# A change to a kernel

A Trainium2 kernel in raw Bass. Each change is traced through the code before it is run; then its result is given, and at the end why.

## The inputs

From the reference program:

~~~python
kernel_name = 'mk_decoder_postln_d2_seqx_r8_b56c59'
~~~

The reference program's inputs, by name, type and shape:

~~~text
x: float32 [16, 64, 128]
ctx_1024: float32 [16, 64, 128]
mask_Bx1x1xS2_ik0: int32 [16, 1, 1, 64]
L0_attn_wq: float32 [128, 128]
L0_attn_bq: float32 [128]
L0_attn_wk: float32 [128, 128]
L0_attn_bk: float32 [128]
L0_attn_wv: float32 [128, 128]
L0_attn_bv: float32 [128]
L0_attn_wp: float32 [128, 128]
L0_attn_bp: float32 [128]
L0_xattn_Wq: float32 [128, 128]
L0_xattn_bq: float32 [128]
L0_xattn_Wk: float32 [128, 128]
L0_xattn_bk: float32 [128]
L0_xattn_Wv: float32 [128, 128]
L0_xattn_bv: float32 [128]
L0_xattn_Wo: float32 [128, 128]
L0_xattn_bo: float32 [128]
L0_ffn_gate_w: float32 [8, 128]
L0_ffn_wg: float32 [8, 512, 128]
L0_ffn_wu: float32 [8, 512, 128]
L0_ffn_wd: float32 [8, 128, 512]
L1_attn_W_qkv: float32 [128, 3072]
L1_attn_W_out: float32 [1024, 128]
L1_xattn_Wq: float32 [128, 128]
L1_xattn_Wk: float32 [128, 128]
L1_xattn_Wv: float32 [128, 128]
L1_xattn_Wo: float32 [128, 128]
L1_ffn_W_fc: float32 [512, 128]
L1_ffn_ln_w: float32 [512]
L1_ffn_ln_b: float32 [512]
L1_ffn_W_proj: float32 [128, 512]
~~~

## The kernel

This version passes the check below. Parts that the changes do not touch are left out, as marked.

~~~python
from contextlib import ExitStack
import numpy as np
import concourse.bass as bass
from concourse import mybir
F32 = mybir.dt.float32
BF16 = mybir.dt.bfloat16
I32 = mybir.dt.int32
U32 = mybir.dt.uint32
ALU = mybir.AluOpType
ACT = mybir.ActivationFunctionType
AX = mybir.AxisListType
P = 128
BATCH, SEQ = 16, 64
NT = BATCH * SEQ // P
HEADS = 16
DH = 8
DW = 64
PAIRS = HEADS // 2
EXPERTS, INNER = 8, 512
# ... lines 20 to 25 left out
BLOCKS = (2 * BATCH * SEQ + 8 * (P - 1)) // P
# ... lines 27 to 29 left out
def bf16_parts(value):
    parts, rest = [], np.float32(value)
    for _ in range(3):
        bits = np.array(rest, np.float32).view(np.uint32)
        part = np.array(bits & np.uint32(0xFFFF0000), np.uint32).view(np.float32)
# ... lines 35 to 49 left out
    for col, fill in ((C_FILL0, -1e9), (C_FILL1, -1e12)):
        for j, part in enumerate(bf16_parts(fill * np.sqrt(DH))):
# ... lines 52 to 62 left out
def decoder_kernel(nc, A, out):
    with ExitStack() as ctx:
        def sb(name, shape, dt=F32):
            return ctx.enter_context(nc.sbuf_tensor(name, shape, dt))
        def sem(name):
            return ctx.enter_context(nc.semaphore(name))
        running = {}
        class Mark:
            def __init__(self, name, total=0):
                if name not in running:
                    running[name] = [sem(name), 0]
                self.sem, self.base = running[name]
                running[name][1] += total
            def at(self, n):
                return self.sem, self.base + n
# ... lines 78 to 82 left out
        PS = ctx.enter_context(nc.psum_tensor("banks", [P, 8, BANK], F32))
        B_S, B_PT, B_Y, B_OX, B_K, B_Q = 0, 2, 4, 5, 6, 7
        cst = sb("cst", [P, C_END])
        X = sb("X", [P, NT, P])
        XR = sb("XR", [P, NT, P])
        XT = sb("XT", [P, NT * P])
# ... lines 89 to 91 left out
        PT = sb("PT", [P, 2, PAIRS, P])
# ... lines 93 to 139 left out
        before = sb("before", [P, NT + 1, EXPERTS], BF16)
# ... lines 141 to 153 left out
        routed = nc.dram_tensor("routed_rows", (ROWS, P), F32, kind="Internal").ap()
        ident = cst[:, C_ID:C_ID + P]
        def region(start, size, pattern=None, **k):
            v = U[:, start:start + size]
            return v.rearrange(pattern, **k) if pattern else v
        RAWW = region(0, 1536, "p (w f) -> p w f", w=12)
        CTXR = region(1536, 1024, "p (t f) -> p t f", t=NT)
        mki = region(2560, 1024).bitcast(I32).rearrange("p (t k) -> p t k", t=NT)
        mri = U[0:6, 3584:4096].bitcast(I32).rearrange("p (t k) -> p t k", t=NT)
        RAW = region(4096, 6144, "p (n w i) -> p n w i", n=4, w=3)
        SG = PR[:, 0, :].rearrange("p (k t) -> p k t", k=2)
        HF = PR[:, 1, :].rearrange("p (k t) -> p k t", k=2)
        HT = PT[:, 1].rearrange("p r q -> p (r q)").rearrange("p (n c t) -> p n c t", n=2, c=CH)
        LB = PT[:, 0, 0:4]
# ... lines 168 to 174 stand in the diff
        FH = region(0, 1024, "p (n i) -> p n i", n=2)
        FN = region(1024, 1024, "p (n i) -> p n i", n=2)
        FT = region(2048, 1024, "p (n c t) -> p n c t", n=2, c=CH)
        s_id = sem("identity_loaded")
        s_cst = sem("cst_loaded")
# ... lines 180 to 185 left out
        s_raw = [sem("expert_weights_loaded_%d" % n) for n in range(4)]
# ... lines 187 to 195 left out
        s_z = sem("blocks_zeroed")
        s_tern = sem("ternary_weights_made")
        s_out = sem("output_stored")
        s_rt = sem("routing_constants_made")
        s_zt = sem("zero_tile_made")
# ... lines 201 to 206 stand in the diff
                  "L0_xattn_Wq", "L0_xattn_Wk", "L0_xattn_Wv", "L0_xattn_Wo",
                  "L1_xattn_Wq", "L1_xattn_Wk", "L1_xattn_Wv", "L1_xattn_Wo"]
        block = ctx.enter_context(nc.Block())
        class Transposes:
            def __init__(self, name, groups, banks):
                self.groups, self.banks = groups, banks
                self.mm, self.copied = sem(name + "_transposed"), [sem(name + "_copied_act"), sem(name + "_copied_dve")]
            def pe(self, pe, some=None):
                for g in some or range(len(self.groups)):
# ... lines 216 to 221 left out
                    bank = self.banks[g % len(self.banks)]
                    for n, (src, k) in enumerate(blocks):
                        m = pe.transpose(PS[:, bank, n * P:n * P + k], src, ident[0:k, 0:k])
                    m.then_inc(self.mm, 1)
            def copies(self, eng, part, some=None):
                for g in some or range(len(self.groups)):
                    if g % 2 != part:
                        continue
                    _, blocks, dst = self.groups[g]
                    eng.wait_ge(self.mm, g + 1)
                    src = PS[:, self.banks[g % len(self.banks)], 0:sum(k for _, k in blocks)]
                    if part == 0:
                        eng.activation(dst, src, ACT.Copy).then_inc(self.copied[0], 1)
                    else:
                        eng.tensor_copy(dst, src).then_inc(self.copied[1], 1)
            def done(self, eng, n=None):
                n = len(self.groups) if n is None else n
                eng.wait_ge(self.copied[0], (n + 1) // 2)
                if n > 1:
                    eng.wait_ge(self.copied[1], n // 2)
        def x_group(g):
            return ([(s_id, 16), (s_x[g], 16)], [(X[:, 4 * g + j, :], P) for j in range(4)], XT[:, BANK * g:BANK * (g + 1)])
# ... lines 244 to 253 left out
        class Norm:
            def __init__(self, name):
# ... lines 256 to 260 left out
                self.ln = Mark("normed", NT)
# ... lines 262 to 272 left out
            def apply(self, dve, i, src):
                dve.wait_ge(*self.rstd.at(i + 1))
                dve.tensor_scalar(X[:, i, :], src, mv[:, i % 2, 0:1], rstd[:, i % 2, :],
                                  ALU.subtract, ALU.mult).then_inc(self.ln.sem, 1)
                dve.wait_ge(*self.ln.at(i + 1))
        class Stage:
# ... lines 279 to 297 stand in the diff
                pe.transpose(PS[:, B_OX, 2 * P:3 * P], X[:, i, :], ident).then_inc(self.norm.xmm.sem, 1)
            def x_act(self, act, job):
                i = job.i
                act.wait_ge(*self.norm.xmm.at(i + 1))
                act.activation(XT[:, i * P:(i + 1) * P], PS[:, B_OX, 2 * P:3 * P], ACT.Copy).then_inc(self.norm.xev.sem, 1)
            def r_dve(self, dve, job):
                i = job.i
                dve.wait_ge(*self.o_mm.at(i + 1))
                res = X
                if self.row is not None:
                    res = XR
                    dve.wait_ge(*self.res.at(i + 1))
                dve.tensor_tensor(R[:, i % 2, :], PS[:, B_OX, P:2 * P], res[:, i, :], ALU.add).then_inc(self.norm.r.sem, 1)
# ... lines 311 to 316 left out
            def max_dve(self, dve, job):
                i, n = job.i, job.n
                dve.wait_ge(*self.s_mm.at(i + 1))
                s = PS[:, B_S:B_S + 2, :].rearrange("q g (h k) -> q (g h) k", k=SEQ)
                dve.tensor_reduce(mx[:, n % 2, :], s, AX.X, ALU.max).then_inc(self.max.sem, 1)
                dve.wait_ge(*self.max.at(i + 1))
                if job.ago(2):
                    dve.wait_ge(*job.ago(2).p_used())
                if self.wide:
                    o = PR[:, n % 2, :].rearrange("q (u a k) -> q a u k", a=2, k=SEQ)
                    dve.tensor_tensor(o, s.rearrange("q (a u) k -> q a u k", a=2),
                                      bc(mx[:, n % 2, :].rearrange("q (a u) -> q a u", a=2), 3, SEQ),
                                      ALU.subtract).then_inc(self.sub.sem, 1)
                else:
                    dve.tensor_tensor(PR[:, n % 2, :].rearrange("q (h k) -> q h k", k=SEQ), s,
                                      bc(mx[:, n % 2, :], 2, SEQ), ALU.subtract).then_inc(self.sub.sem, 1)
            def exp_act(self, act, job):
                act.wait_ge(*self.sub.at(job.i + 1))
                p = PR[:, job.n % 2, :]
                act.activation(p, p, ACT.Exp, scale=self.scale).then_inc(self.exp.sem, 1)
            def t_pe(self, pe, job):
                i, n = job.i, job.n
                pe.wait_ge(*(self.share if self.wide else self.exp).at(i + 1))
                for m in range(2):
                    if job.before:
                        pe.wait_ge(*job.before.pt_read(m))
# ... lines 343 to 345 left out
            def pt_act(self, act, job):
                i, n = job.i, job.n
                if job.ago(2):
                    act.wait_ge(*job.ago(2).pt_used())
                for m in range(2):
                    act.wait_ge(*self.t_mm.at(2 * i + m + 1))
                    act.activation(PT[:, n % 2, 4 * m:4 * m + 4, :].rearrange("p r q -> p (r q)"),
                                   PS[:, B_PT + m, :], ACT.Copy).then_inc(self.pt.sem, 1)
            def p_used(self, i):
                return self.t_mm.at(2 * i + 2)
            def pt_read(self, i, m):
                return self.pt.at(2 * i + m + 1)
            def s_read(self, i):
                return self.sub.at(i + 1)
        class Narrow(Stage):
            def __init__(self, name, w, src, rope=False, bias=None, fill=None, row=None, next_row=None):
                self.w, self.src, self.rope, self.bias, self.fill = w, src, rope, bias, fill
# ... lines 363 to 369 left out
                self.max, self.sub, self.exp = Mark("row_max_made", NT), Mark("max_subtracted", NT), Mark("exponentials_made", NT)
                self.t_mm, self.pt, self.pv = Mark("p_transposed", 2 * NT), Mark("pT_copied", 2 * NT), Mark("v_weighed", NT)
                self.rec, self.yn, self.y_mm = Mark("reciprocals_made", NT), Mark("y_normalized", NT), Mark("y_transposed", NT)
                self.yt, self.o_mm = Mark("yT_copied", NT), Mark("y_projected", NT)
                self.norm = Norm(name)
                self.norm.xr = Mark("bias_added", NT if next_row is not None else 0)
# ... lines 376 to 379 left out
            def qk_read(self, i):
                return [(self.tmpk if self.rope else self.k_ready).at(i + 1), (self.tmpq if self.rope else self.q_ready).at(i + 1)]
            def qk_pe(self, pe, job):
                i = job.i
                if self.input is not None:
                    pe.wait_ge(*self.input.xev.at(i + 1))
# ... lines 386 to 394 stand in the diff
            def v_pe(self, pe, job):
                i = job.i
                if job.ago(3):
                    pe.wait_ge(*job.ago(3).y_read())
                if job.before and not job.before.stage.wide:
                    for s in job.before.v_read():
                        pe.wait_ge(*s)
                for b in range(2):
                    for a in range(2):
                        m = pe.matmul(PS[64 * a:64 * a + 64, B_Y, 384 + 64 * b:448 + 64 * b],
                                      self.src[:, SEQ * (2 * i + b):SEQ * (2 * i + b + 1)],
                                      WT[:, self.w + 2, :].rearrange("f (r a d) -> f a r d", a=2, d=DH)[:, a],
                                      start=True, stop=True)
                m.then_inc(self.v_mm.sem, 1)
            def s_pe(self, pe, job):
                i, n = job.i, job.n
# ... lines 411 to 416 stand in the diff
                    for g in range(2):
                        f = slice(64 * g, 64 * g + 64)
                        pe.matmul(PS[q, B_S + g, :], QS[f, n % 3, q], KB[f, n % 2, b].rearrange("p h k -> p (h k)"),
                                  start=True, stop=False)
                for g in range(2):
                    o = PS[:, B_S + g, :].rearrange("q (h k) -> q h k", h=8)
                    if self.fill is None:
                        m = pe.matmul(o, idb[:, :], bc(caus[:, :], 1, 8), start=False, stop=True)
                    else:
                        m = pe.matmul(o, fills[:, self.fill, :], bc(mrb[:, i, :], 1, 8), start=False, stop=True)
                m.then_inc(self.s_mm.sem, 1)
            def va_pe(self, pe, job):
                i, n = job.i, job.n
                pe.wait_ge(*self.pt.at(2 * i + 2))
                pe.wait_ge(*self.v_ready.at(i + 1))
                if job.after2:
                    for s in job.after2.v_read():
                        pe.wait_ge(*s)
                if job.before:
                    pe.wait_ge(*job.before.y_read())
                w = 2 * (DH + 1)
                for r in range(PAIRS):
                    for b in range(2):
                        m = pe.matmul(PS[64 * b:64 * b + 64, B_Y, w * r:w * (r + 1)], PT[:, n % 2, r, 64 * b:64 * b + 64],
                                      VB[:, n % 3, r, b].rearrange("p a e -> p (a e)"), start=True, stop=True)
                m.then_inc(self.pv.sem, 1)
            def v_read(self, i):
                return [self.v_ready.at(i + 1)]
            def y_pe(self, pe, job):
                i, n = job.i, job.n
                pe.wait_ge(*self.yn.at(i + 1))
                if job.ago(2):
# ... lines 449 to 456 stand in the diff
                pe.matmul(PS[:, B_OX, P:2 * P], yT[:, job.n % 2, :], WT[:, self.w + 3, :],
                          start=True, stop=True).then_inc(self.o_mm.sem, 1)
            def qk_act(self, act, job):
                i, n, ab = job.i, job.n, self.bias
                if ab == 1 and i == 0:
                    act.wait_ge(s_b[1], 16 * NB)
                if self.rope:
                    for qk, bank, s, d in ((1, B_K, self.k_mm, self.tmpk), (0, B_Q, self.q_mm, self.tmpq)):
# ... lines 465 to 468 left out
                        act.activation(TMP[:, n % 2, 2 * (1 - qk):2 * (1 - qk) + 2, :].rearrange("p b k -> p (b k)"),
                                       PS[:, bank, 0:P], ACT.Identity, bias=qkb[:, ab, qk:qk + 1]).then_inc(d.sem, 1)
                    return
                act.wait_ge(*self.q_mm.at(i + 1))
                if job.ago(3):
                    act.wait_ge(*job.ago(3).stage.s_mm.at(job.ago(3).i + 1))
                if ab is None:
# ... lines 476 to 479 left out
            def v_act(self, act, job):
                i, n = job.i, job.n
                act.wait_ge(*self.v_mm.at(i + 1))
                act.wait_ge(s_z, 5)
                if job.ago(3):
                    act.wait_ge(*job.ago(3).pt_used())
                for a in range(2):
                    rows = slice(64 * a, 64 * a + 64)
                    m = act.activation(VB[rows, n % 3, :, :, a, 0:DH].rearrange("p r b d -> p b r d"),
                                       PS[rows, B_Y, 384:512].rearrange("p (b r d) -> p b r d", b=2, d=DH), ACT.Copy)
                m.then_inc(self.v_ready.sem, 1)
            def y_act(self, act, job):
                i, n = job.i, job.n
                act.wait_ge(*self.y_mm.at(i + 1))
                if i >= 2:
                    act.wait_ge(*self.o_mm.at(i - 1))
# ... lines 496 to 500 left out
            def qk_dve(self, dve, job):
# ... lines 502 to 524 left out
                if job.ago(2):
                    dve.wait_ge(*job.ago(2).kt_used())
# ... lines 527 to 529 left out
                else:
                    m = dve.scalar_tensor_tensor(kt, PS[:, B_K, 0:P], qkb[:, ab, 1:2], mk[:, i, :], ALU.add, ALU.mult)
# ... lines 532 to 534 left out
            def y_dve(self, dve, job):
                i, n = job.i, job.n
                dve.wait_ge(*self.pv.at(i + 1))
                y = PS[:, B_Y, 0:(DH + 1) * HEADS].rearrange("q (h e) -> q h e", e=DH + 1)
# ... lines 539 to 544 left out
            def blocks_pool(self, pool, job):
                i, n = job.i, job.n
                pool.wait_ge(*self.k_ready.at(i + 1))
                if job.ago(2):
                    pool.wait_ge(*job.ago(2).kb_used())
                for b in range(2):
                    pool.tensor_tensor(KB[:, n % 2, b], bc(KT[:, n % 2, b, :], 1, 8),
                                       bc(cst[:, C_HEAD:C_HEAD + 8], 2, SEQ), ALU.mult).then_inc(self.kb.sem, 1)
            def kb_used(self, i):
                return self.s_mm.at(i + 1)
            def cos_pool(self, pool, job):
                if self.rope:
# ... lines 557 to 560 left out
                    pool.tensor_tensor(TC[:, n % 2], TMP[:, n % 2], bc(cst[:, C_COS:C_COS + SEQ], 1, 4), ALU.mult)\
                        .then_inc(self.cosd.sem, 1)
                    pool.tensor_tensor(XR[:, i, :], X[:, i, :], rowb[:, 0, :], ALU.add).then_inc(self.res.sem, 1)
            def bias_pool(self, pool, job):
                if self.next_row is not None:
                    i = job.i
                    if i == 0 and self.next_row == 2:
                        pool.wait_ge(*fc.bias.at(1))
                    elif i == 0:
# ... lines 570 to 576 stand in the diff
                self.scale, self.row = float(DW) ** -0.5, None
                self.f_mm, self.f_act, self.f_dve = Mark("wide_projected"), Mark("wide_copied_act"), Mark("wide_copied_dve")
                self.s_mm = Mark("scored", NT)
                self.max, self.sub, self.exp = Mark("row_max_made", NT), Mark("max_subtracted", NT), Mark("exponentials_made", NT)
# ... lines 581 to 616 stand in the diff
                return B_K + f % 2
            def weights_pe(self, pe):
                for g in range(2):
                    for k in range(4):
                        m = pe.transpose(PS[:, g, P * k:P * (k + 1)], WQKV[:, 2, P * (4 * g + k):P * (4 * g + k + 1)], ident)
                    m.then_inc(self.wv_mm.sem, 1)
            def products_pe(self, pe):
# ... lines 624 to 626 left out
                for g in range(2):
                    for k in range(4):
                        for a in range(2):
                            rows, u = slice(64 * a, 64 * a + 64), 4 * g + k
                            m = pe.matmul(PS[:, 2 - 2 * g + a, P * k:P * (k + 1)], WVT[rows, u, :], WOUT[rows, u, :],
                                          start=True, stop=True)
                    m.then_inc(self.vo_mm.sem, 1)
            def weights_copy(self, eng, part):
                eng.wait_ge(*self.wv_mm.at(part + 1))
                self.copy(eng, part, WVT[:, 4 * part:4 * part + 4, :].rearrange("p u f -> p (u f)"), PS[:, part, :])\
                    .then_inc(self.wv_cp[part].sem, 1)
            def products_copy(self, eng, part):
                for g in range(2):
                    eng.wait_ge(*self.vo_mm.at(g + 1))
                    self.copy(eng, part, WVO[:, part, 4 * g:4 * g + 4, :].rearrange("p u f -> p (u f)"), PS[:, 2 - 2 * g + part, :])\
                        .then_inc(self.vo_cp[part].sem, 1)
            def qkw_pe(self, pe, job):
# ... lines 644 to 647 left out
                        pe.wait_ge(*c.at(2))
                for f in range(4):
                    bank = self.fill(pe, self.qk_fill(i) + f)
                    for k in range(4):
                        u = 4 * (f % 2) + k
# ... lines 653 to 676 stand in the diff
                        for b in range(2):
                            m = pe.matmul(PS[64 * b:64 * b + 64, B_S + a, SEQ * u:SEQ * (u + 1)],
# ... lines 679 to 698 stand in the diff
                i, n = job.i, job.n
                if i >= 2:
                    eng.wait_ge(*self.s_mm.at(i - 1))
                for k in range(4):
                    f = self.qk_fill(i) + k
# ... lines 704 to 719 stand in the diff
                pool.wait_ge(*self.rec.at(i + 1))
                p = PR[:, n % 2, :].rearrange("q (h k) -> q h k", k=SEQ)
                pool.tensor_tensor(p, p, bc(rs[:, n % 2, :], 2, SEQ), ALU.mult).then_inc(self.share.sem, 1)
            def sum_dve(self, dve, job):
                i, n = job.i, job.n
                dve.wait_ge(*self.exp.at(i + 1))
                s = PR[:, n % 2, :].rearrange("q (h k) -> q h k", k=SEQ)
                dve.tensor_reduce(mx[:, n % 2, :], s, AX.X, ALU.add).then_inc(self.sum.sem, 1)
# ... lines 728 to 731 left out
        class Ternary(Stage):
            def __init__(self, name):
# ... lines 734 to 741 left out
                self.t_mm, self.ht, self.o_mm = Mark("hidden_transposed"), Mark("hiddenT_copied"), Mark("ternary_projected")
                self.norm = Norm(name)
            def s_read(self, i):
                return self.gelu.at(i + 1)
            def magnitudes(self, dve):
                dve.wait_ge(s_fc, 64)
                for n in range(2):
                    dve.tensor_reduce(gam[:, n:n + 1], FCW[:, n].rearrange("p c f -> p (c f)"), AX.X, ALU.add,
# ... lines 750 to 786 left out
            def s_pe(self, pe, job):
# ... lines 788 to 791 left out
                if i < 2:
                    pe.wait_ge(*job.ago(i + 1).s_read())
# ... lines 794 to 799 left out
            def pt_act(self, act, job):
# ... lines 801 to 803 left out
            def exp_act(self, act, job):
# ... lines 805 to 808 left out
                act.activation(FH[:, i % 2, :], PS[:, B_S + i % 2, :], ACT.Gelu).then_inc(self.gelu.sem, 1)
# ... lines 810 to 829 left out
            def va_pe(self, pe, job):
                i = job.i
                pe.wait_ge(*self.n.at(i + 1))
                if i >= 2:
                    pe.wait_ge(*self.ht.at(i - 1))
                else:
                    pe.wait_ge(*job.ago(i + 1).pt_read(i))
                for c in range(CH):
                    m = pe.transpose(PS[:, B_PT + i % 2, P * c:P * (c + 1)], FN[:, i % 2, P * c:P * (c + 1)], ident)
                m.then_inc(self.t_mm.sem, 1)
            def ya_act(self, act, job):
                i = job.i
                act.wait_ge(*self.t_mm.at(i + 1))
                if i >= 2:
                    act.wait_ge(*self.o_mm.at(i - 1))
                act.activation(FT[:, i % 2].rearrange("p c t -> p (c t)"), PS[:, B_PT + i % 2, :], ACT.Copy).then_inc(self.ht.sem, 1)
            def o_pe(self, pe, job):
                i = job.i
                pe.wait_ge(*self.ht.at(i + 1))
                if job.before:
                    pe.wait_ge(*job.before.r_read())
                if job.ago(2) and job.ago(2).stage is not self:
                    pe.wait_ge(*job.ago(2).x_read())
                for c in range(CH):
                    m = pe.matmul(PS[:, B_OX, P:2 * P], FT[:, i % 2, c, :], FCT[:, 1, c, :], start=(c == 0), stop=(c == CH - 1))
                m.then_inc(self.o_mm.sem, 1)
            def x_pe(self, pe, job):
                pass
            def x_act(self, act, job):
                pass
        class Tile:
            def __init__(self, stage, i, n, stream):
                self.stage, self.i, self.n, self.stream = stage, i, n, stream
            def ago(self, k):
                return self.stream[self.n - k] if self.n >= k else None
            @property
            def before(self):
                return self.ago(1)
            @property
            def after(self):
                return self.stream[self.n + 1] if self.n + 1 < len(self.stream) else None
            @property
            def after2_any(self):
                return self.stream[self.n + 2] if self.n + 2 < len(self.stream) else None
            @property
            def after2(self):
                t = self.after2_any
                return t if t and not isinstance(t.stage, Ternary) and not t.stage.wide else None
# ... lines 878 to 883 left out
            def s_read(self):
                return self.stage.s_read(self.i)
            def y_read(self):
                return self.stage.y_read(self.i)
            def v_read(self):
                return self.stage.v_read(self.i)
# ... lines 890 to 893 left out
            def x_read(self):
                return self.stage.norm.xev.at(self.i + 1)
            def r_read(self):
                return self.stage.norm.r.at(self.i + 1)
        def stream_of(*stages):
            tiles = []
            for st in stages:
                for i in range(NT):
                    tiles.append(Tile(st, i, len(tiles), tiles))
            return tiles
        DEPTH = 6
# ... lines 905 to 912 stand in the diff
            for j in range(len(tiles) + DEPTH):
                a = at(tiles, j - 2)
                if a:
                    a.stage.s_pe(pe, a)
                y = at(tiles, j - 5)
                if y:
                    y.stage.y_pe(pe, y)
                b = at(tiles, j - 1)
                if b:
                    b.stage.qkw_pe(pe, b)
                b = at(tiles, j)
                after_v = a and a.stage.wide
                if b and not after_v:
                    b.stage.qk_pe(pe, b)
                if a:
                    a.stage.v_pe(pe, a)
                extra(pe, j, False)
                t, v = at(tiles, j - 3), at(tiles, j - 4)
                if v and v.stage.wide:
                    v.stage.va_pe(pe, v)
                if t:
                    t.stage.t_pe(pe, t)
                if v:
                    v.stage.ty_pe(pe, v)
                first_v = v and not v.stage.wide and y and y.stage.wide
                if first_v:
                    v.stage.va_pe(pe, v)
                if y:
                    y.stage.o_pe(pe, y)
                if v and not first_v and not v.stage.wide:
                    v.stage.va_pe(pe, v)
# ... lines 944 to 947 left out
                x = turned(tiles, j)
# ... lines 949 to 951 left out
        def stream_act(act, tiles, extra):
            for j in range(len(tiles) + DEPTH):
                y = at(tiles, j - 5)
                if y:
                    y.stage.y_act(act, y)
                b, q, v = at(tiles, j), at(tiles, j - 1), at(tiles, j - 2)
                if q:
                    q.stage.qkw_copies(act, 0, q)
                after_v = v and v.stage.wide
# ... lines 961 to 973 stand in the diff
                if w:
                    w.stage.ya_act(act, w)
                if v and not hidden:
                    v.stage.exp_act(act, v)
                if b and after_v:
                    b.stage.qk_act(act, b)
                x = turned(tiles, j)
                if x:
                    x.stage.x_act(act, x)
                extra(act, j, True)
        def stream_dve(dve, tiles, extra):
            for j in range(len(tiles) + DEPTH):
                y = at(tiles, j - 5)
                if y:
                    y.stage.y_dve(dve, y)
                t, x = at(tiles, j - 3), turned(tiles, j)
# ... lines 990 to 994 left out
                if t and not hidden:
                    t.stage.sum_dve(dve, t)
                v = at(tiles, j - 2)
                if v:
                    v.stage.max_dve(dve, v)
# ... lines 1000 to 1007 stand in the diff
                    w.stage.ya_dve(dve, w)
                r = summed(tiles, j)
                if r:
                    r.stage.r_dve(dve, r)
                if hidden:
# ... lines 1013 to 1016 left out
        def stream_pool(pool, tiles, extra):
            for j in range(len(tiles) + DEPTH):
                t = at(tiles, j - 3)
                if t:
                    t.stage.shares_pool(pool, t)
                b = at(tiles, j - 1)
                if b:
                    b.stage.blocks_pool(pool, b)
                b = at(tiles, j)
# ... lines 1026 to 1029 left out
                r = summed(tiles, j)
                if r:
                    r.stage.rsqrt_pool(pool, r)
                x = turned(tiles, j)
# ... lines 1034 to 1038 left out
        class Routed:
# ... lines 1040 to 1057 left out
            def weights_pe(self, pe, g):
                e, w = g // 3, g % 3
                if w == 0:
                    pe.wait_ge(s_raw[e % 4], 48 * (e // 4 + 1))
# ... lines 1062 to 1065 left out
                else:
                    pe.wait_ge(*pre[-1].s_read())
# ... lines 1068 to 1089 left out
            def choose(self, dve, k):
# ... lines 1091 to 1105 left out
                for t in range(lo, hi):
# ... lines 1107 to 1110 left out
                    dve.tensor_tensor(before[:, t + 1, :], before[:, t, :], chosen[:, t, :], ALU.add).then_inc(self.bef.sem, 1)
            def rank_bank(self, k):
                return B_K if k == len(GROUPS) - 1 else B_Q
            def rank_pe(self, pe, k):
# ... lines 1115 to 1120 left out
                bank = self.rank_bank(k)
# ... lines 1122 to 1129 left out
            def place(self, dve, k):
# ... lines 1131 to 1138 left out
                dve.tensor_reduce(posf[:, lo:hi, :], pm[:, 0:n], AX.X, ALU.add).then_inc(self.posf.sem, 1)
# ... lines 1140 to 1149 left out
            def map_dve(self, dve):
# ... lines 1151 to 1161 left out
                dve.tensor_reduce(count, full, AX.X, ALU.add).then_inc(mark.sem, 1)
# ... lines 1163 to 1166 left out
                dve.tensor_reduce(end, upto, AX.X, ALU.add).then_inc(mark.sem, 1)
# ... lines 1168 to 1170 left out
                dve.tensor_reduce(which, past[:, :, 0:7], AX.X, ALU.add).then_inc(mark.sem, 1)
# ... lines 1172 to 1175 left out
                dve.tensor_reduce(skip, past, AX.X, ALU.add).then_inc(mark.sem, 1)
# ... lines 1177 to 1187 left out
            def rows_sp(self, sp):
                sp.wait_ge(*self.map.at(12))
# ... lines 1190 to 1192 left out
                sp.wait_ge(s_sc, 16 * 2 * NT)
                def load(j):
                    if j >= 4:
                        sp.wait_ge(*self.xt_mm.at(j - 3))
                    sp.dma_start(XG[:, j % 4, :], routed[bass.ds(at[j], P), :]).then_inc(s_xg[j % 4], 16)
                for j in range(4):
                    load(j)
                for j in range(BLOCKS):
                    if j + 4 < BLOCKS:
                        load(j + 4)
                    sp.wait_ge(*self.ycp.at(j + 1))
                    sp.dma_start(routed[bass.ds(at[j], P), :], YS[:, j % 3, :]).then_inc(s_ys[j % 3], 16)
            def block_pe(self, pe, j):
                pe.wait_ge(s_xg[j % 4], 16 * (j // 4 + 1))
# ... lines 1207 to 1259 left out
            def pe(self, pe):
# ... lines 1261 to 1288 left out
                pe.wait_ge(*self.silu.at(BLOCKS))
                wide.weights_pe(pe)
                pe.wait_ge(*self.xgt.at(BLOCKS))
                fct.pe(pe, [0])
                pe.wait_ge(*self.ycp.at(BLOCKS))
                fct.pe(pe, [1])
                pe.wait_ge(*self.mul.at(BLOCKS))
# ... lines 1296 to 1345 left out
            def pool(self, pool):
                self.scatter(pool, len(GROUPS) - 1)
                pool.wait_ge(s_xg[0], 16)
# ... lines 1349 to 1351 left out
                for k in range(3):
                    pool.wait_ge(s_ys[k], 16 * len(range(k, BLOCKS, 3)))
# ... lines 1354 to 1387 left out
            def apply(self, dve, t):
                norm = self.norm
                dve.wait_ge(*norm.rstd.at(t + 1))
                dve.tensor_scalar(X[:, t, :], R[:, t % 2, :], mv8[:, t, 0:1], rstd8[:, t, :],
                                  ALU.subtract, ALU.mult).then_inc(norm.ln.sem, 1)
            def x_pe(self, pe, t):
                norm = self.norm
                pe.wait_ge(*norm.ln.at(t + 1))
                if t >= 1:
                    pe.wait_ge(*norm.xev.at(t))
                pe.transpose(PS[:, B_OX, 2 * P:3 * P], X[:, t, :], ident).then_inc(norm.xmm.sem, 1)
            def x_act(self, act, t):
                norm = self.norm
                act.wait_ge(*norm.xmm.at(t + 1))
                act.activation(XT[:, t * P:(t + 1) * P], PS[:, B_OX, 2 * P:3 * P], ACT.Copy).then_inc(norm.xev.sem, 1)
# ... lines 1403 to 1406 left out
        moe = Routed(a1.norm)
        wide = Wide("wide")
        wide.input = moe.norm
# ... lines 1410 to 1471 left out
        def post_pe(pe, j, late):
            for t in TURNED.get((j, late), ()):
                moe.x_pe(pe, t)
            if j == 4 and not late:
                pe.wait_ge(*moe.norm.xev.at(NT))
# ... lines 1477 to 1487 left out
        def load_biases(eng, b):
            w, o = (("L0_attn_b", "p"), ("L0_xattn_b", "o"))[b]
            for n, x in enumerate("qk"):
                eng.dma_start(qkb[:, b, n:n + 1], A[w + x].rearrange("(p o) -> p o", o=1)).then_inc(s_b[b], 16)
            eng.dma_start(bvc[:, b:b + 1], A[w + "v"].rearrange("(p o) -> p o", o=1)).then_inc(s_b[b], 16)
            eng.dma_start(rowb[:, b, :], A[w + o].partition_broadcast(P)).then_inc(s_b[b], 16)
        @block.sync
        def _(sp):
            def load(dst, src, s, **k):
                sp.dma_start(dst, src, **k).then_inc(s, 16)
            x = A["x"].rearrange("(t b) s f -> (b s) t f", b=2)
            load(X[:, 0:4, :], x[:, 0:4], s_x[0])
            for n in range(4):
                load(RAWW[:, n, :], A[WNAMES[n]], s_w0)
            load_biases(sp, 0)
            load(X[:, 4:8, :], x[:, 4:8], s_x[1])
# ... lines 1504 to 1507 left out
            load_biases(sp, 1)
            mask = A["mask_Bx1x1xS2_ik0"].rearrange("(t b) x y k -> b (x y) t k", b=2)
            load(mki.rearrange("p t (b k) -> p t b k", b=2),
                 A["mask_Bx1x1xS2_ik0"].rearrange("(t b) x y k -> (x y) t b k", b=2).to_broadcast([P, NT, 2, SEQ]), s_m)
            for j in range(3):
                load(mri[2 * j:2 * j + 2, :, :], mask[:, 0], s_m)
            def load_expert(e):
                for w, name in enumerate(("L0_ffn_wg", "L0_ffn_wu")):
                    load(RAW[:, e % 4, w].rearrange("p (c h) -> p c h", c=CH),
                         A[name][e].rearrange("(c i) h -> i c h", c=CH), s_raw[e % 4])
                load(RAW[:, e % 4, 2], A["L0_ffn_wd"][e], s_raw[e % 4])
# ... lines 1519 to 1525 left out
            sp.wait_ge(s_zt, 1)
            load(routed.rearrange("(p r) f -> p r f", p=P), bc(zero[:, :], 1, ROWS // P), s_zr)
            weights.done(sp)
            later.done(sp)
            sp.wait_ge(s_mk0, 2)
            sp.wait_ge(s_mk, 1)
            load(U[:, 0:3 * HEADS * DW], A["L1_attn_W_qkv"], s_wide)
            for e in range(4, EXPERTS):
# ... lines 1534 to 1539 stand in the diff
                sp.dma_start(out_v[:, i, :], X[:, i, :]).then_inc(s_out, 16)
            sp.wait_ge(s_out, 16 * NT)
        @block.gpsimd
        def _(pool):
            pool.memset(half[:, :], -0.5).then_inc(s_half, 1)
            pool.memset(zero[:, :], 0.0).then_inc(s_zt, 1)
# ... lines 1546 to 1548 left out
            for b in range(2):
                for a in range(2):
                    pool.tensor_copy(VB[:, :, :, b, a, DH], bc(cst[:, C_HALF + a:C_HALF + a + 1], 1, 3).to_broadcast([P, 3, PAIRS]))\
# ... lines 1552 to 1557 left out
            moe.pool(pool)
            stream_pool(pool, post, no_pool)
        @block.scalar
        def _(act):
# ... lines 1562 to 1566 left out
            moe.act(act)
# ... lines 1568 to 1570 left out
        def _(dve):
# ... lines 1572 to 1574 left out
            dve.tensor_copy(caus[:, :], cst[:, C_CAUSAL:C_CAUSAL + SEQ]).then_inc(s_bf, 1)
# ... lines 1576 to 1581 left out
            dve.memset(before[:, 0, :], 0.0).then_inc(s_rt, 1)
# ... lines 1583 to 1606 left out
~~~

## The check

Each version is built for the chip and then run in the instruction-level simulator with its race detector on. The run must end, and the outputs must be finite and agree with the reference within bounds. A version can fail by a data race, a semaphore race, a deadlock, NaN or inf, wrong values, a read of memory that it has not written, or a refusal by the build. The simulator fills memory that was never written with NaN and refuses most reads of bytes that still belong to an earlier tile.

## Change 1, to the kernel above

~~~diff
--- before.py
+++ after.py
@@ -168,7 +168,8 @@
         FA = PT[:, 0].rearrange("p (n c) q -> p n (c q)", n=2)
         WRAW = region(0, 3072, "p (m c) -> p c m", c=3)
         QK = region(0, 4096, "p (n c u t) -> p n c u t", n=2, c=2, u=PAIRS)
-        VW = region(4096, 6144, "p (n b u f) -> p n b u f", n=3, b=2, u=PAIRS)
+        XS = region(4096, 1024, "p (t f) -> p t f", t=NT)
+        PX = region(5120, 4096, "p (n a u b q) -> p n a u b q", n=2, a=2, u=PAIRS, b=2)
         WFREE = WALL[:, 0:3, :, :].rearrange("p e w i -> p (e w i)")
         WVT = WFREE[:, 0:1024].rearrange("p (u f) -> p u f", u=PAIRS)
         WVO = WFREE[:, 1024:3072].rearrange("p (a u f) -> p a u f", a=2, u=PAIRS)
@@ -201,6 +202,7 @@
         s_zr = sem("routed_rows_zeroed")
         s_sc = sem("tokens_scattered")
         s_xg = [sem("routed_tokens_loaded_%d" % k) for k in range(4)]
+        HALVES = [(s_raw[k], 96) for k in range(4)] + [(s_xg[k], 16 * len(range(k, BLOCKS, 4))) for k in range(4)]
         s_ys = [sem("expert_outputs_stored_%d" % k) for k in range(3)]
         s_yg = [sem("expert_outputs_gathered_%d" % t) for t in range(NT)]
         WNAMES = ["L0_attn_wq", "L0_attn_wk", "L0_attn_wv", "L0_attn_wp",
@@ -279,19 +281,18 @@
             def none(self, eng, job):
                 pass
             qk_pe = qkw_pe = v_pe = s_pe = t_pe = va_pe = ty_pe = vb_pe = y_pe = o_pe = x_pe = none
-            qk_act = v_act = pt_act = y_act = exp_act = x_act = ya_act = none
+            qk_act = v_act = pt_act = y_act = exp_act = x_act = ya_act = first_weighed_act = none
             y_dve = ya_dve = sum_dve = max_dve = qk_dve = none
             blocks_pool = cos_pool = hidden_pool = bias_pool = shares_pool = none
             wide = False
             def qkw_copies(self, eng, part, job):
                 pass
-            vw_copies = qkw_copies
             def x_pe(self, pe, job):
                 i = job.i
                 pe.wait_ge(*self.norm.ln.at(i + 1))
                 if i + 1 < NT:
                     pe.wait_ge(*self.norm.r.at(i + 2))
-                elif job.after is not None and not self.wide:
+                elif job.after is not None:
                     pe.wait_ge(*job.after.stage.norm.r.at(1))
                 if i >= 1:
                     pe.wait_ge(*self.norm.xev.at(i))
@@ -386,9 +387,6 @@
                 if job.before:
                     for s in job.before.stage.qk_read(job.before.i):
                         pe.wait_ge(*s)
-                if job.ago(2) and job.ago(2).stage.wide:
-                    for s in job.ago(2).v_read():
-                        pe.wait_ge(*s)
                 for bank, w, src, s in ((B_K, 1, self.src, self.k_mm), (B_Q, 0, XT, self.q_mm)):
                     pe.matmul(PS[:, bank, 0:P], WT[:, self.w + w, :], src[:, P * i:P * (i + 1)],
                               start=True, stop=True).then_inc(s.sem, 1)
@@ -411,6 +409,9 @@
                 pe.wait_ge(*self.q_ready.at(i + 1))
                 if job.before:
                     pe.wait_ge(*job.before.s_read())
+                if job.ago(3) and job.ago(3).stage.wide:
+                    for s in job.ago(3).stage.px_read(job.ago(3).i, 1):
+                        pe.wait_ge(*s)
                 for b in range(2):
                     pe.wait_ge(*self.kb.at(2 * i + b + 1))
                     q = slice(64 * b, 64 * b + 64)
@@ -449,8 +450,6 @@
                     pe.wait_ge(*job.ago(2).x_read())
                 if job.before:
                     pe.wait_ge(*job.before.r_read())
-                    if job.before.stage.wide:
-                        pe.wait_ge(*job.before.x_read())
                 pe.transpose(PS[:, B_OX, 0:P], ysb[:, n % 2, :], ident).then_inc(self.y_mm.sem, 1)
             def o_pe(self, pe, job):
                 pe.wait_ge(*self.yt.at(job.i + 1))
@@ -570,7 +569,7 @@
                         pool.wait_ge(s_b[1], 16 * NB)
                     pool.wait_ge(*self.norm.ln.at(i + 1))
                     pool.tensor_tensor(XR[:, i, :], X[:, i, :], rowb[:, self.next_row, :], ALU.add).then_inc(self.norm.xr.sem, 1)
-        DVE_FILLS = [0, 0, 0, 1, 0, 1, 0, 1]
+        DVE_FILLS = [0, 0, 0, 1]
         class Wide(Stage):
             wide = True
             def __init__(self, name):
@@ -581,36 +580,30 @@
                 self.sum, self.rec = Mark("wide_summed", NT), Mark("reciprocals_made", NT)
                 self.share = Mark("shares_made", NT)
                 self.t_mm, self.pt = Mark("p_transposed", 2 * NT), Mark("pT_copied", 2 * NT)
+                self.px_mm = Mark("x_weighed", 2 * NT)
+                self.px_cp = [Mark("weighed_x_copied_act", 2 * NT), Mark("weighed_x_copied_dve", 2 * NT)]
                 self.o_mm = Mark("y_projected", NT)
                 self.wv_mm, self.wv_cp = Mark("wide_v_weights_transposed"), [Mark("wide_v_weights_copied_act"), Mark("wide_v_weights_copied_dve")]
                 self.vo_mm, self.vo_cp = Mark("wide_v_weights_projected"), [Mark("wide_products_copied_act"), Mark("wide_products_copied_dve")]
                 self.norm = Norm(name)
             def pt_used(self, i):
-                return self.o_mm.at(i + 1)
+                return self.px_mm.at(2 * i + 2)
             def y_read(self, i):
-                return self.norm.r.at(i + 1)
+                return self.sub.at(i + 1)
             def kt_used(self, i):
                 return self.s_mm.at(i + 1)
             kb_used = kt_used
-            def v_read(self, i):
-                return self.fills_read(self.v_fill(i) + 3)
+            def px_read(self, i, b):
+                return [c.at(2 * i + b + 1) for c in self.px_cp]
             def by(self, f):
-                return DVE_FILLS[self.kind(f)]
-            def kind(self, f):
-                if f < 4:
-                    return f
-                if f < 8 * NT - 4:
-                    return (f - 4) % 8
-                return 4 + f % 4
+                return DVE_FILLS[f % 4]
             def fills_read(self, f):
                 d = sum(self.by(k) for k in range(f + 1))
                 return [self.f_act.at(f + 1 - d), self.f_dve.at(d)]
             def qk_read(self, i):
                 return self.fills_read(self.qk_fill(i) + 3)
             def qk_fill(self, i):
-                return 8 * i - 4 if i else 0
-            def v_fill(self, i):
-                return 8 * i + 8 if i < NT - 1 else 8 * NT - 4
+                return 4 * i
             def fill(self, pe, f):
                 if f >= 2:
                     pe.wait_ge(*self.fills_read(f - 2)[self.by(f - 2)])
@@ -653,24 +646,63 @@
                         m = pe.matmul(PS[:, bank, P * k:P * (k + 1)], WQKV[:, f // 2, P * u:P * (u + 1)],
                                       XT[:, P * i:P * (i + 1)], start=True, stop=True)
                     m.then_inc(self.f_mm.sem, 1)
-            def v_pe(self, pe, job):
-                i = job.i
-                for f in range(4):
-                    b, g = f // 2, f % 2
-                    bank = self.fill(pe, self.v_fill(i) + f)
-                    if f == 0 and job.after and not job.after.stage.wide:
-                        for s in job.after.stage.qk_read(job.after.i):
-                            pe.wait_ge(*s)
+            def weigh_pe(self, pe, job, b):
+                i, n = job.i, job.n
+                if b == 0:
+                    pe.wait_ge(*self.pt.at(2 * i + 2))
+                    pe.wait_ge(HALVES[i][0], HALVES[i][1] + 32)
+                    pe.wait_ge(*job.after2_any.s_read())
+                else:
+                    for s in self.px_read(i, 0):
+                        pe.wait_ge(*s)
+                for a in range(2):
+                    rows = slice(64 * a, 64 * a + 64)
+                    m = pe.matmul(PS[:, B_S + a, :], (X if a == b else XS)[rows, i, :],
+                                  PT[rows, n % 2, :, 64 * b:64 * b + 64], start=True, stop=True)
+                m.then_inc(self.px_mm.sem, 1)
+            def va_pe(self, pe, job):
+                self.weigh_pe(pe, job, 0)
+            def ty_pe(self, pe, job):
+                self.weigh_pe(pe, job, 1)
+            def weighed_copy(self, eng, part, job, b):
+                i, n = job.i, job.n
+                if i >= 2 and b == 0:
+                    eng.wait_ge(*self.o_mm.at(i - 1))
+                eng.wait_ge(*self.px_mm.at(2 * i + b + 1))
+                self.copy(eng, part, PX[:, n % 2, part, :, b, :], PS[:, B_S + part, :].rearrange("p (u q) -> p u q", u=PAIRS))\
+                    .then_inc(self.px_cp[part].sem, 1)
+            def v_act(self, act, job):
+                pass
+            def first_weighed_act(self, act, job):
+                self.weighed_copy(act, 0, job, 0)
+            def ya_act(self, act, job):
+                self.weighed_copy(act, 0, job, 1)
+            def ya_dve(self, dve, job):
+                for b in range(2):
+                    self.weighed_copy(dve, 1, job, b)
+            def o_pe(self, pe, job):
+                i, n = job.i, job.n
+                for s in self.px_read(i, 1):
+                    pe.wait_ge(*s)
+                if job.before:
+                    pe.wait_ge(*job.before.r_read())
+                if job.ago(2):
+                    pe.wait_ge(*job.ago(2).x_read())
+                for u in range(PAIRS):
                     for a in range(2):
-                        m = pe.matmul(PS[64 * a:64 * a + 64, bank, :], XT[:, SEQ * (2 * i + b):SEQ * (2 * i + b + 1)],
-                                      WVO[:, a, 4 * g:4 * g + 4, :].rearrange("p u f -> p (u f)"), start=True, stop=True)
-                    m.then_inc(self.f_mm.sem, 1)
+                        h = 2 * u + a
+                        m = pe.matmul(PS[:, B_OX, P:2 * P], PX[:, n % 2, a, u].rearrange("p b q -> p (b q)"), WVO[:, a, u, :],
+                                      start=(h == 0), stop=(h == HEADS - 1))
+                m.then_inc(self.o_mm.sem, 1)
             def s_pe(self, pe, job):
                 i, n = job.i, job.n
                 for s in self.fills_read(self.qk_fill(i) + 3):
                     pe.wait_ge(*s)
                 if job.before:
                     pe.wait_ge(*job.before.s_read())
+                if job.ago(3):
+                    for s in self.px_read(i - 3, 1):
+                        pe.wait_ge(*s)
                 for u in range(PAIRS):
                     for a in range(2):
                         rows = slice(64 * a, 64 * a + 64)
@@ -679,20 +711,6 @@
                                           QK[rows, n % 2, 0, u, 64 * b:64 * b + 64], QK[rows, n % 2, 1, u, 64 * b:64 * b + 64],
                                           start=True, stop=True)
                 m.then_inc(self.s_mm.sem, 1)
-            def va_pe(self, pe, job):
-                i, n = job.i, job.n
-                pe.wait_ge(*self.pt.at(2 * i + 2))
-                for s in self.v_read(i):
-                    pe.wait_ge(*s)
-                if job.before:
-                    pe.wait_ge(*job.before.r_read())
-                if job.ago(2):
-                    pe.wait_ge(*job.ago(2).x_read())
-                for u in range(PAIRS):
-                    for b in range(2):
-                        m = pe.matmul(PS[64 * b:64 * b + 64, B_OX, P:2 * P], PT[:, n % 2, u, 64 * b:64 * b + 64], VW[:, n % 3, b, u, :],
-                                      start=(u == 0), stop=(u == PAIRS - 1))
-                m.then_inc(self.o_mm.sem, 1)
             def copy(self, eng, part, o, s):
                 return eng.activation(o, s, ACT.Copy) if part == 0 else eng.tensor_copy(o, s)
             def qkw_copies(self, eng, part, job):
@@ -704,16 +722,6 @@
                     if self.by(f) == part:
                         eng.wait_ge(*self.f_mm.at(f + 1))
                         self.copy(eng, part, QK[:, n % 2, k // 2, 4 * (k % 2):4 * (k % 2) + 4, :].rearrange("p u t -> p (u t)"),
-                                  PS[:, B_K + k % 2, :]).then_inc((self.f_act, self.f_dve)[part].sem, 1)
-            def vw_copies(self, eng, part, job):
-                i, n = job.i, job.n
-                if i >= 3:
-                    eng.wait_ge(*self.o_mm.at(i - 2))
-                for k in range(4):
-                    f = self.v_fill(i) + k
-                    if self.by(f) == part:
-                        eng.wait_ge(*self.f_mm.at(f + 1))
-                        self.copy(eng, part, VW[:, n % 3, k // 2, 4 * (k % 2):4 * (k % 2) + 4, :].rearrange("p u f -> p (u f)"),
                                   PS[:, B_K + k % 2, :]).then_inc((self.f_act, self.f_dve)[part].sem, 1)
             def shares_pool(self, pool, job):
                 i, n = job.i, job.n
@@ -905,8 +913,7 @@
         def at(tiles, j):
             return tiles[j] if 0 <= j < len(tiles) else None
         def summed(tiles, j):
-            t, w = at(tiles, j - 5), at(tiles, j - 4)
-            return w if w and w.stage.wide else t if t and not t.stage.wide else None
+            return at(tiles, j - 5)
         def turned(tiles, j):
             return summed(tiles, j - 1)
         def stream_pe(pe, tiles, extra):
@@ -961,13 +968,13 @@
                 if b and not after_v:
                     b.stage.qk_act(act, b)
                 if v:
-                    v.stage.vw_copies(act, 0, v)
                     v.stage.v_act(act, v)
                 extra(act, j, False)
-                t = at(tiles, j - 3)
+                t, w = at(tiles, j - 3), at(tiles, j - 4)
+                if w:
+                    w.stage.first_weighed_act(act, w)
                 if t:
                     t.stage.pt_act(act, t)
-                w = at(tiles, j - 4)
                 hidden = v and isinstance(v.stage, Ternary)
                 if hidden:
                     v.stage.exp_act(act, v)
@@ -1000,8 +1007,6 @@
                 b, q = at(tiles, j), at(tiles, j - 1)
                 if q:
                     q.stage.qkw_copies(dve, 1, q)
-                if v:
-                    v.stage.vw_copies(dve, 1, v)
                 extra(dve, j, False)
                 w = at(tiles, j - 4)
                 if w:
@@ -1534,6 +1539,10 @@
                 sp.wait_ge(*moe.w_mm.at(3 * (e - 3)))
                 load_expert(e)
             moe.rows_sp(sp)
+            for t in range(NT):
+                sp.wait_ge(*moe.norm.ln.at(t + 1))
+                for a in range(2):
+                    sp.dma_start(XS[64 * a:64 * a + 64, t, :], X[64 - 64 * a:128 - 64 * a, t, :]).then_inc(HALVES[t][0], 16)
             out_v = out.rearrange("(t b) s f -> (b s) t f", b=2)
             for i in range(NT):
                 sp.wait_ge(*fc.norm.ln.at(i + 1))
~~~

### Trace

1. Hunks in order.
   - Views: `VW` is replaced by `XS` (U columns 4096 to 5119) and `PX` (5120 to 9215).
   - `HALVES`: eight pairs that reuse `s_raw` and `s_xg`.
   - `Stage`: `first_weighed_act` is added and `vw_copies` goes. `x_pe` of a wide tile 7 now waits on the next stage's first `r`.
   - Narrow: `qk_pe` loses a V-fill wait, `s_pe` gains a `px_read` wait on `ago(3)`, and `y_pe` loses `before.x_read()`.
   - Wide: 4 fills per tile in banks 6 and 7 instead of 8. Probabilities weigh X into banks 0 and 1, the result is copied to `PX`, and `o_pe` projects it with `WVO` into bank 5.
   - `summed` becomes `j - 5` for all stages. The ACT and DVE streams are reordered, and SP loads `XS`.

2. Do the views fit? `PX` has n·a·u·b = 2·2·8·2 = 64 groups of 64, which is 4096, ending at 9216. `XS` is 8·128 = 1024. The removed `VW` reached 10240, so U has room.
   `XS` and `PX` overlie `RAW`. The `XS` DMA is issued after `sp.wait_ge(*moe.norm.ln.at(t + 1))`. Those norms follow the gathers, and `pool.wait_ge(s_ys[k], ...)` waits for every expert block to be stored. The `RAW` readers feed those blocks, so they precede the DMA.

3. Are the `HALVES` counts exact? An expert makes three loads of 16, so 48. Experts k and k+4 give 96 on `s_raw[k]`. `BLOCKS` = (2048+1016)//128 = 23, so `s_xg` reaches 96, 96, 96 and 80.
   Two half-tile loads add 32, and `weigh_pe` waits for base + 32, the full total of both DMAs. Could the new increments meet an older wait? PE consumed the old loads before the blocks finished, and SP sees `ln` only afterwards. Pool's `wait_ge(s_xg[0], 16)` also precedes that. Old increments and waits are ordered before the new DMAs.

4. Is the arithmetic the same? `PT` holds partitions (a, k), then u, then query (b, q). For a = b, `X[rows]` is batch b. For a=0, b=1, `XS[0:64]` is X[64:128], batch 1; for a=1, b=0, `XS[64:128]` is X[0:64], batch 0. Both are right.
   The output is [128 features, 8·64], one 2 KiB bank per a. Both operands start at 64a, and the two row tiles go to different banks, as the Trainium skill's PSUM page demands. A 3-D moving operand against a flat output already appears in Narrow `v_pe`.
   `o_pe` uses lhsT `PX[:, n % 2, a, u]` as [feature, (b q)] and rhs `WVO[:, a, u, :]`, and sums h = 0 to 15 with start only at 0. This is (P·X)·(WvWo) rather than P·(X·WvWo), equal up to fp32 rounding. No other matmul enters the group, since the 16 are issued consecutively.

5. Do banks 0 and 1 collide? First trip with weighing, j=4: PE issues `s_pe`(2), then `va_pe`(0), which waits `after2_any.s_read()`, `sub` of tile 2, so DVE has finished reading the scores. `ty_pe`(0) then waits `px_read(0, 0)` from both engines.
   At j=5, `s_pe`(3) waits `px_read(0, 1)`. Middle, j=9: tile 5 is weighed after `sub` of tile 7. At j=10, `s_pe` of tile 8 is Narrow and waits on `ago(3)`, tile 5. Last, j=11: tile 7 waits for `sub` of tile 9, and tile 10 at j=12 waits for tile 7's copies. Closed by the new Narrow wait.

6. Does the order within a trip lock up? At j, ACT runs `qkw_copies`(j-1), `first_weighed_act`(j-4), `pt_act`(j-3), `ya_act`(j-4), `exp_act`(j-2). DVE runs `sum_dve`(j-3), `max_dve`(j-2), `qkw_copies`, `ya_dve`(j-4), `r_dve`(j-5).
   - `va_pe` needs `s_pe`, `max_dve`, the previous trip's `pt` and the tile's `XS` loads; ACT is not needed for the maximum.
   - `t_pe`(j-3) follows it and needs `share`, which starts from `sum_dve` in this trip, before DVE blocks in `ya_dve`.
   - `ty_pe` needs the first ACT copy, placed before `pt_act`, and the first DVE copy.
   No cycle appears.

7. Fills: ACT takes 4i to 4i+2 and DVE takes 4i+3. Fill 4i+3 waits on 4i+1 (ACT, same trip, before the weighing copies). Fill 4i+1 waits on 4i-1 (DVE, previous trip). `fills_read(31)` is ACT 24 and DVE 8, equal to the totals. With V fills gone from banks 6 and 7, the removed `qk_pe` wait has nothing left to protect; tile 8 still waits `before.stage.qk_read(7)`.

8. Slots: `pt_used` is `px_mm.at(2 * i + 2)`. `pt_act` of tile j-3 needs tile j-5, weighed one trip earlier. `PX[n % 2]` is rewritten only after `o_mm.at(i - 1)`, tile i-2, projected one trip earlier. The b=1 copy follows b=0 on the same engine, so that wait covers it.
   X is overwritten by the wide norm after `o_mm`, and so after the weighing, which waited for the `XS` DMA reading X.

9. Bank 5: `o_pe` waits `r_read` of the previous tile and `x_read` of `ago(2)`. Tile 0 has neither, yet `post_pe` at j=4 waits `moe.norm.xev.at(NT)` and `o_pe`(0) is at j=5.
   Boundary, j=13: `y_pe`(8) waits xev of tile 6 (j=12) and r of tile 7 (j=12). `x_pe`(7) comes after `o_pe`(8) and waits `job.after.stage.norm.r.at(1)`, which `r_dve`(8) supplies in trip 13. `y_pe`(9) at 14 waits xev of tile 7. So dropping `before.x_read()` opens no overlap; keeping it would have circled with the new `x_pe` wait.
   Narrow query input lags 8 tiles, while `x_act` runs at j-6: tile 8 at j=8 needs tile 0, turned at j=6.

10. Bank 4: wide `y_read` is now `sub`. Wide writes nothing there, so the weaker wait suffices. Wide `v_read` is gone; the printed callers exclude wide by `not job.before.stage.wide` or through `after2`.
    `WVO` readiness is awaited in `qkw_pe`, mostly left out; `pe.wait_ge(*c.at(2))` matches the two product copies per engine.

11. Three semaphores are added (`px_mm` and two `px_cp`). The total cannot be formed from the printed lines; the core has 256, of which some are reserved.

12. Weighing: no printed fault remains. The riskiest access is the weighed X written over the score banks, closed by `after2_any.s_read()` and the `ago(3)` `px_read` waits in both `s_pe` bodies. The residue is the unseen semaphore total and the left-out lines. The forecast is a pass.

Verdict before the run: it passes the check (chance of passing: 82 in 100).

### Result

The version passed the check.

## Why change 1 passed

A near version failed with a semaphore race:

~~~text
SemaphoreRace: PE (I-6119) waits for semaphore $134 halves_exchanged >= 32, which can be met by SP (I-352) (incremented it to 16), SP (I-353) (incremented it to 32) and also by SP (I-373) (incremented it to 240), SP (I-374) (incremented it to 256): on hardware the wait may pass after either.
~~~

From that version to this one:

~~~diff
--- before.py
+++ after.py
@@ -203,5 +203,5 @@
         s_sc = sem("tokens_scattered")
         s_xg = [sem("routed_tokens_loaded_%d" % k) for k in range(4)]
-        s_xs = sem("halves_exchanged")
+        HALVES = [(s_raw[k], 96) for k in range(4)] + [(s_xg[k], 16 * len(range(k, BLOCKS, 4))) for k in range(4)]
         s_ys = [sem("expert_outputs_stored_%d" % k) for k in range(3)]
         s_yg = [sem("expert_outputs_gathered_%d" % t) for t in range(NT)]
@@ -651,5 +651,5 @@
                 if b == 0:
                     pe.wait_ge(*self.pt.at(2 * i + 2))
-                    pe.wait_ge(s_xs, 32 * (i + 1))
+                    pe.wait_ge(HALVES[i][0], HALVES[i][1] + 32)
                     pe.wait_ge(*job.after2_any.s_read())
                 else:
@@ -1543,5 +1543,5 @@
                 sp.wait_ge(*moe.norm.ln.at(t + 1))
                 for a in range(2):
-                    sp.dma_start(XS[64 * a:64 * a + 64, t, :], X[64 - 64 * a:128 - 64 * a, t, :]).then_inc(s_xs, 16)
+                    sp.dma_start(XS[64 * a:64 * a + 64, t, :], X[64 - 64 * a:128 - 64 * a, t, :]).then_inc(HALVES[t][0], 16)
             out_v = out.rearrange("(t b) s f -> (b s) t f", b=2)
             for i in range(NT):
~~~

The easiest place to break is the exchange of halves. SP waits only on `moe.norm.ln.at(t + 1)` before each pair of DMAs. It never waits for the earlier pairs to land, so all eight pairs can be in flight together.

The near version counted the sixteen DMAs on one `s_xs`, and PE waited `32 * (i + 1)`. The message names its `halves_exchanged >= 32`: meant for I-352 and I-353, it can also be met by I-373 and I-374, whose counts 240 and 256 are those of the last pair.

The Trainium skill's DMA page gives the rule: DMAs run on engines that finish independently, so with several in flight on one semaphore a threshold can pass before the earlier one has landed. It asks for one semaphore per in-flight slot.

`HALVES[t][0]` gives each tile its own semaphore. PE waits `HALVES[i][1] + 32`, the full total of that tile's two DMAs, so no proper part of them can satisfy it.

Reuse needs exact bases. Each `s_raw` ends at 96 after two experts of three loads. The `s_xg` end at 96, 96, 96 and 80, since `BLOCKS` is 23. PE's expert work consumed those loads before the norms that release the exchange. Part of that chain lies in left-out lines, and the checker's pass agrees with it.

On a chip. No chip run of this version is shown, and a pass in the simulator leaves that open.

The trace in hindsight. The forecast was right. Step 3 decided it: it recounted 96, 96, 96 and 80, found that the wait asks for "the full total of both DMAs", and ordered the old waits before the new increments. It did not spell out that the eight pairs can overlap, which is why each tile has its own semaphore here.

The order of gathers before norms in steps 2 and 3 and the `WVO` wait in step 10 rested partly on left-out lines. Step 11 left the semaphore total open. The pass settles that the build accepts the total and that the checker sees no race on the reused semaphores.

To carry over. When a loop of DMAs is issued without waiting for the earlier ones, check that each consumer waits for the full total of all the DMAs that can be in flight on its semaphore, so that no proper part of them can satisfy it; if the semaphore is reused, recount its earlier increments and check that the new ones come after its old waits, or after the increments those waits counted.
